# A change to a kernel

A Trainium2 kernel in Tile for eight cores. Each change is traced through the code before it is run; then its result is given, and at the end why.

## The inputs

From the reference program:

~~~python
kernel_name = 'mk_conv_preact_d1_conv_nhwc256_de0d3d'
~~~

The reference program's inputs, by name, type and shape, before any split over the cores:

~~~text
x: bfloat16 [4, 64, 64, 256]
L0_conv_coarse: bfloat16 [4, 32, 32, 256]
L0_conv_attend_w: bfloat16 [256, 256]
L0_conv_select_w: bfloat16 [256, 256]
L0_conv_offset_w: bfloat16 [512, 512]
L0_conv_om_w: bfloat16 [3, 3, 512, 216]
L0_conv_om_b: bfloat16 [216]
L0_conv_dcn_w: bfloat16 [3, 3, 256, 256]
L0_conv_dcn_b: bfloat16 [256]
~~~

## The kernel

This version passes the check below.

~~~python
from contextlib import ExitStack
import ml_dtypes
import numpy as np
import concourse.bass as bass
import concourse.tile as tile
from concourse import mybir
from concourse.libnrt import (
    PhysicalAddress,
    get_dma_mask_from_physical,
    logical_to_physical_core_id,
)
BF = mybir.dt.bfloat16
F32 = mybir.dt.float32
U16 = mybir.dt.uint16
ALU = mybir.AluOpType
ACTF = mybir.ActivationFunctionType
PSUM = bass.MemoryType.PSUM
SP = mybir.EngineType.SP
POOL = mybir.EngineType.Pool
H = W = 64
C = 256
NG, NK = 8, 9
GK = NG * NK
HALF_ROWS = 32
TROWS, TCOLS = 50, 42
REACH = 8
WROWS = 24
WIN = WROWS * TCOLS
IDX_MAX = 22 * TCOLS + 40
FCOLS = 66
FMAX = 64 * FCOLS + 64
MAGIC = 12582912.0
NBLK = 8
OMS = 216 // 8
UPC = 6 * 64 + 6 * 32
def input_shard_spec():
    b = ("core_a", "core_b")
    return {
        "x": (b, None, None, None),
        "L0_conv_coarse": (b, None, None, None),
        "L0_conv_om_w": (None, None, None, ("core_a", "core_b", "hbm")),
    }
def _consts():
    bf = ml_dtypes.bfloat16
    p = np.arange(128)
    eye = np.eye(128, dtype=np.float32)
    perm = (p[:, None] == ((p % 8) * 16 + p // 8)[None, :]).astype(np.float32)
    mats = np.concatenate([eye, -TCOLS * perm, -perm], axis=1).astype(bf)
    hx = np.zeros((32, 64), np.float32)
    for u in range(64):
        i = u // 2
        o = i - 1 if u % 2 == 0 else i + 1
        hx[i, u] += 0.75
        hx[min(max(o, 0), 31), u] += 0.25
    def up_matrix(shift, lo, hi, first):
        m = np.zeros((4, 32, 6, 64), np.float32)
        n = np.zeros((4, 32, 6, 32), np.float32)
        for j in range(6):
            u = shift + j
            if u < lo or u >= hi:
                continue
            i = u // 2
            o = i - 1 if u % 2 == 0 else i + 1
            if lo == 0:
                o = min(max(o, 0), 31)
            for row, wt in ((i, 0.75), (o, 0.25)):
                m[row - first, :, j, :] += wt * hx
                n[row - first, :, j, :] += wt * np.eye(32, dtype=np.float32)
        return np.concatenate([m.reshape(128, 384), n.reshape(128, 192)], axis=1)
    mid = up_matrix(1 + 2 * 8, -100, 200, 8)
    ups = np.zeros((2, 2, 128, UPC), np.float32)
    ups[0, 0] = up_matrix(-3, 0, 64, 0)
    ups[1, 0] = mid
    ups[0, 1] = mid
    ups[1, 1] = up_matrix(32 + 27, 0, 64, 28)
    ups = np.concatenate([np.stack([mid, mid])[:, None], ups], axis=1)
    ups = ups.transpose(0, 2, 1, 3).reshape(2, 128, 3 * UPC).astype(bf)
    tab = np.zeros((2, 128, 20), np.float32)
    for h in range(2):
        for q in range(8):
            tab[h, :, q] = 32 * h + 4 * q + p // 32 + 1
        for s in range(2):
            tab[h, :, 8 + s] = 32 * s + p % 32 + 1
        tab[h, :, 10] = h
        tab[h, :, 11] = 1 - h
        ky = np.minimum(p // 8, 8) // 3 - 1
        for blk in range(8):
            rb, s = blk // 2, blk % 2
            start = 32 * h + 8 * rb + ky - REACH
            colbase = -1 if s == 0 else 23
            tab[h, :, 12 + blk] = IDX_MAX - ((63 - start) * TCOLS + 63 - colbase)
    grp = (p[:, None] // 8 == p[None, :] // 8).astype(np.float32) / (8.0 * H * W)
    kc = np.zeros((1, 216), np.float32)
    for ch in range(144):
        k = (ch // 2) % 9
        kc[0, ch] = (k // 3 - 1) if ch % 2 == 0 else (k % 3 - 1)
    hup = np.zeros((4, 32, 3, 2, 4, 32), np.float32)
    for kx in range(3):
        for sd in range(2):
            for c in range(32):
                u = 32 * sd + c + kx - 1
                if 0 <= u < 64:
                    for r in range(4):
                        hup[r, :, kx, sd, r, c] = hx[:, u]
    pair = np.zeros((8, 128, 8), np.float32)
    for r in range(8):
        pair[r, :, r // 2 * 2 : r // 2 * 2 + 2] = 1.0
    return mats, ups, tab, grp, kc.astype(bf), pair, hup.reshape(128, 768).astype(bf)
def kernel(tc, ins, outs):
    nc = tc.nc
    V, A, P, T, S = nc.vector, nc.scalar, nc.gpsimd, nc.tensor, nc.sync
    x, coarse = ins["x"], ins["L0_conv_coarse"]
    out = outs[0]
    mats_np, ups_np, tab_np, grp_np, kc_np, pair_np, hup_np = _consts()
    mats_d = nc.inline_tensor(mats_np, name="c_mats")
    ups_d = nc.inline_tensor(ups_np, name="c_ups")
    tab_d = nc.inline_tensor(tab_np, name="c_tab")
    grp_d = nc.inline_tensor(grp_np, name="c_grp")
    pair_d = nc.inline_tensor(pair_np, name="c_pair")
    hup_d = nc.inline_tensor(hup_np, name="c_hup")
    kc_d = nc.inline_tensor(kc_np, name="c_kc")
    group = [list(range(8))]
    recv = nc.dram_tensor("recv", [4, H, W, C], BF, kind="Internal")
    recv_far = nc.dram_tensor("recv_far", [4, H, W, C], BF, kind="Internal")
    iscr = [nc.dram_tensor(f"iscr{b}", [GK, 16, 32], U16, kind="Internal") for b in range(NBLK)]
    spid = S.partition_id()
    h = S.snap(spid % 2)
    with ExitStack() as top:
        const = top.enter_context(tc.tile_pool(name="const", bufs=1))
        wk = top.enter_context(tc.tile_pool(name="wk", bufs=1))
        wp3 = top.enter_context(tc.tile_pool(name="wp3", bufs=1))
        psp = top.enter_context(tc.tile_pool(name="psp", bufs=1, space=PSUM))
        mats = const.tile([128, 384], BF, name="mats")
        ident, mrow, mcol = mats[:, 0:128], mats[:, 128:256], mats[:, 256:384]
        tab = const.tile([128, 20], F32, name="tab")
        brow = const.tile([128, 216], BF, name="brow")
        ones = const.tile([128, 128], BF, name="ones")
        dcnb = const.tile([128, 2], BF, name="dcnb")
        sel = const.tile([128, 2, C], BF, name="sel")
        tabs = [
            const.tile([128, TROWS, TCOLS, 2], BF, name="tabL"),
            const.tile([128, TROWS, TCOLS, 2], BF, name="tabR"),
        ]
        Wf = const.tile([128, 2, 8, 2 * 9 * OMS], BF, name="Wf")
        Wd = const.tile([128, 9, 2, C], BF, name="Wd")
        xs = const.tile([128, 3, 2, 2, 34, 32], BF, name="xs")
        cv = const.tile([128, 2, 34, 32], BF, name="cv")
        zs = const.tile([128, 8, 8, 3, OMS], BF, name="zs")
        hup = const.tile([128, 3, 2, 128], BF, name="hup")
        fcx = const.tile([128, 16, C], BF, name="fcx")
        small = const.tile([128, 64], F32, name="small")
        reach = const.tile([128, 2 * NBLK], F32, name="reach")
        reachs = const.tile([128, 8, 1], F32, name="reachs")
        reach1 = const.tile([128, 1], F32, name="reach1")
        far = const.tile([128, 1], BF, name="far")
        farn = const.tile([128, 1], mybir.dt.int32, name="farn")
        def bank(name="ps"):
            return psp.tile([128, 512], F32, name=name, tag="ps", bufs=3)
        def zhalf(q, half, z):
            n = 0
            for c in range(2):
                for ky in range(3):
                    l = cv[:, c, 4 * q + ky : 4 * q + ky + 4, :].rearrange("p r c -> p (r c)")
                    w0 = (c * 9 + 3 * ky) * OMS
                    T.matmul(
                        z[:, 0 : 12 * OMS],
                        l,
                        Wf[:, 1, 4 * half : 4 * half + 4, w0 : w0 + 3 * OMS],
                        start=n == 0,
                        stop=n == 5,
                    )
                    n += 1
            A.copy(zs[:, q, 4 * half : 4 * half + 4].rearrange("p r k m -> p (r k m)"), z[:, 0 : 12 * OMS])
        def zquad(q):
            for half in range(2):
                zhalf(q, half, bank("z"))
        def conv_tile(b, t, om):
            rb, s = b // 2, b % 2
            o = om[:, t, 0:216]
            T.matmul(o, ones[:], brow[:], start=True, stop=False)
            for kx in range(3):
                T.matmul(o, hup[:, kx, s, :], zs[:, 2 * rb + t, :, kx, :], start=False, stop=False)
            for kt in range(2):
                for k in range(9):
                    r = 8 * rb + 4 * t + k // 3
                    l = xs[:, k % 3, kt, s, r : r + 4, :].rearrange("p r c -> p (r c)")
                    w0 = (kt * 9 + k) * OMS
                    T.matmul(o, l, Wf[:, 0, :, w0 : w0 + OMS], start=False, stop=kt == 1 and k == 8)
        def new_om():
            return psp.tile([128, 2, 256], F32, name="om", tag="om", bufs=2)
        class Prep:
            def __init__(self, b, om, whole=None):
                self.b, self.om, self.whole = b, om, whole
            def farthest(self):
                for i in range(2):
                    past = wk.tile([128, 2, 144], BF, name="past")
                    A.activation(
                        past[:],
                        self.om[:, :, 0:144],
                        ACTF.Relu,
                        bias=small[:, 40:41],
                        scale=1.0 - 2 * i,
                        accum_out=reach[:, 2 * self.b + i : 2 * self.b + i + 1],
                    )
            def coords_u(self, t):
                b, om = self.b, self.om
                rb, s = b // 2, b % 2
                if t == 0:
                    self.u = wk.tile([128, 2, GK, 2], F32, name="u")
                uv = self.u[:].rearrange("p t (k g) y -> p t k g y", g=NG)
                q = om[:, t, 0:144].rearrange("p (g k y) -> p k g y", k=NK, y=2)
                A.activation(uv[:, t, :, :, 0], q[:, :, :, 0], ACTF.Relu, bias=tab[:, 2 * rb + t : 2 * rb + t + 1])
                A.activation(uv[:, t, :, :, 1], q[:, :, :, 1], ACTF.Relu, bias=tab[:, 8 + s : 9 + s])
            def coords_v(self):
                self.v = wk.tile([128, 2, GK, 2], F32, name="v")
                A.activation(self.v[:], self.u[:], ACTF.Relu, bias=small[:, 32:33], scale=-1.0)
                self.m = wk.tile([128, 2, GK], BF, name="m")
                A.activation(
                    self.m[:].rearrange("p t (k g) -> p t k g", g=NG),
                    self.om[:, :, 144:216].rearrange("p t (g k) -> p t k g", k=NK),
                    ACTF.Sigmoid,
                )
            def coords(self):
                self.coords_u(0)
                self.coords_u(1)
                self.coords_v()
            def round(self):
                r = wk.tile([128, 2, GK, 2], F32, name="r")
                V.tensor_scalar(r[:], self.v[:], -0.5, MAGIC, ALU.add, ALU.add)
                self.nn = wk.tile([128, 2, 2, GK], BF, name="nn")
                A.activation(
                    self.nn[:].rearrange("p t y e -> p t e y"), r[:], ACTF.Identity, bias=small[:, 33:34]
                )
            def index(self):
                b, nn, row = self.b, self.nn, mrow
                origin, top = tab[0:GK, 12 + b : 13 + b], 35
                if self.whole is not None:
                    row, origin, top = self.whole, small[0:GK, 39:40], 37
                ip = bank("ip")
                for t in range(2):
                    o = ip[0:GK, 0:256].rearrange("p (l h) -> p l h", h=16)[:, :, 8 * t : 8 * t + 8]
                    T.matmul(o, nn[:, t, 0], row, start=True, stop=False)
                    T.matmul(o, nn[:, t, 1], mcol, start=False, stop=True)
                sidx = wk.tile([GK, 16, 16], F32, name="sidx")
                A.activation(
                    sidx[:],
                    ip[0:GK, 0:256].rearrange("p (l h) -> p l h", h=16),
                    ACTF.Relu,
                    bias=origin,
                    scale=-1.0,
                )
                self.ixt = wk.tile([GK, 16, 2, 16], U16, name="ixt")
                for y in range(2):
                    A.activation(
                        self.ixt[:, :, y], sidx[:], ACTF.Relu, bias=small[0:GK, top + y : top + y + 1], scale=-1.0
                    )
            def index_store(self):
                S.dma_start(out=iscr[self.b][:], in_=self.ixt[:].rearrange("e l y i -> e l (y i)"))
            def index_direct(self, lo, hi):
                if lo == 0:
                    self.ix = wk.tile([128, NK, 32], U16, name="ix", bufs=2)
                for k in range(lo, hi):
                    S.dma_start(
                        out=self.ix[:, k, :], in_=self.ixt[NG * k : NG * k + NG].rearrange("g l y i -> g l (y i)")
                    )
            def index_load(self):
                b = self.b
                self.ix = wk.tile([128, NK, 32], U16, name="ix", bufs=2)
                S.dma_start(out=self.ix[:], in_=iscr[b][:].rearrange("(k g) l i -> (g l) k i", g=NG))
            def frac(self):
                self.fr = wk.tile([128, 2, 2, GK], BF, name="fr")
                nv = self.nn[:].rearrange("p t y e -> p t e y")
                V.tensor_tensor(self.fr[:].rearrange("p t y e -> p t e y"), self.v[:], nv, ALU.subtract)
            def wy0(self):
                self.wy = wk.tile([128, 2, 2, GK], BF, name="wy")
                V.tensor_tensor(self.wy[:, :, 0], self.m[:], self.fr[:, :, 0], ALU.mult)
            def wy1(self):
                V.tensor_tensor(self.wy[:, :, 1], self.m[:], self.wy[:, :, 0], ALU.subtract)
            def w40(self):
                self.w4 = wk.tile([128, 2, 2, 2, GK], BF, name="w4")
                fx = self.fr[:, :, 1].unsqueeze(2).broadcast_to([128, 2, 2, GK])
                V.tensor_tensor(self.w4[:, :, 0], self.wy[:], fx, ALU.mult)
            def w41(self):
                V.tensor_tensor(self.w4[:, :, 1], self.wy[:], self.w4[:, :, 0], ALU.subtract)
            def weights(self):
                self.frac()
                self.wy0()
                self.wy1()
                self.w40()
                self.w41()
            def weights_t(self, both=False):
                self.wT = wk.tile([GK, 2, 512, 2], BF, name="wT", bufs=2)
                for y in range(2):
                    wp = bank("wp")
                    for xx in range(2):
                        for t in range(2):
                            o = wp[0:GK].rearrange("p (n x) -> p n x", x=2)[:, 128 * t : 128 * t + 128, xx]
                            T.matmul(o, self.w4[:, t, xx, y], ident, start=True, stop=True)
                    (V.tensor_copy if both and y else A.copy)(
                        self.wT[:, y], wp[0:GK].unsqueeze(2).broadcast_to([GK, 512, 2])
                    )
        def load_x(b):
            for t in range(2):
                r = 8 * (b // 2) + 4 * t
                S.dma_start(
                    out=fcx[:, 2 * b + t, :],
                    in_=x[0, bass.ds(h * 32 + r, 4), 32 * (b % 2) : 32 * (b % 2) + 32, :],
                )
        preps = {}
        w3s = {}
        def load_w(j, q=S):
            b, k3 = j // 3, j % 3
            if b >= NBLK:
                return
            w3 = w3s[j] = wp3.tile([128, 3, 2048], BF, name="w3", bufs=3)
            wT = preps[b].wT
            for kk in range(3):
                k = 3 * k3 + kk
                q.dma_start(
                    out=w3[:, kk],
                    in_=wT[NG * k : NG * k + NG]
                    .rearrange("g y n d -> g (y n d)")
                    .unsqueeze(1)
                    .broadcast_to([NG, 16, 2048]),
                )
        with ExitStack() as st:
            sp = st.enter_context(tc.tile_pool(name="start", bufs=1))
            attw = sp.tile([128, 2, C], BF, name="attw")
            offx = sp.tile([128, 2, 512], BF, name="offx")
            offc = sp.tile([128, 2, 512], BF, name="offc")
            omw = sp.tile([128, 9, 4 * OMS], BF, name="omw")
            wmine = sp.tile([128, 2, 2 * 9 * OMS], BF, name="wmine")
            selT = sp.tile([128, 2, C], BF, name="selT")
            grp = sp.tile([128, 128], F32, name="grp")
            mfb = sp.tile([128, 2], BF, name="mfb")
            part = sp.tile([128, 4], F32, name="part")
            parts = sp.tile([128, 8, 4], F32, name="parts")
            picked = sp.tile([128, 4, 8], F32, name="picked")
            pair = sp.tile([128, 8], F32, name="pair")
            xo = sp.tile([128, 16, 258], BF, name="xo")
            xh = sp.tile([128, C], BF, name="xh")
            sp.tile([128, 1312], BF, name="pad")
            xT = sp.tile([128, 2, 34, W], BF, name="xT")
            dg = sp.tile([128, 2, 128], F32, name="dg")
            AT = sp.tile([128, 4, 512], BF, name="AT")
            cg = sp.tile([128, 9, C], BF, name="cg")
            sp.tile([128, 1500], BF, name="pad2")
            ups = sp.tile([128, 3, UPC], BF, name="ups")
            manual = tc.manual_schedule(
                engines={mybir.EngineType.PE, mybir.EngineType.DVE, SP, mybir.EngineType.Activation, POOL}
            )
            st.enter_context(manual)
            V.memset(ones[:], 1.0)
            V.memset(brow[:], 0.0)
            V.memset(small[:, 32:33], 65.0)
            V.memset(small[:, 33:34], -MAGIC)
            V.memset(small[:, 40:41], 1.0 - REACH)
            V.memset(small[:, 22:24], -0.5)
            V.memset(small[:, 35:36], float(IDX_MAX))
            V.memset(small[:, 36:37], float(IDX_MAX + TCOLS))
            V.memset(xo[:, :, 0:1], 1.0)
            V.memset(xo[:, :, 257:258], 1.0)
            P.memset(xs[:, 0, :, 0, :, 0:1], 0.0)
            P.memset(xs[:, 2, :, 1, :, 31:32], 0.0)
            P.memset(tabs[0][:, :, 0, :], 0.0)
            P.memset(tabs[1][:, :, 41, :], 0.0)
            offw = ins["L0_conv_offset_w"]
            base = [(11, 0), (14, 0), (16, 1), (16, 4), (16, 7), (16, 10), (15, 13), (12, 16), (9, 19)]
            def load_coarse(g):
                mul, off = base[g]
                S.dma_start(
                    out=cgt(g),
                    in_=coarse[0, bass.ds(h * mul + off, 4), :, :].rearrange("r w c -> (r w) c"),
                )
            def cgt(g):
                return late[:, g - 3, :] if g in (3, 4) else cg[:, g, :]
            def load_ups(v):
                S.dma_start(
                    out=ups[:, v],
                    in_=ups_d[bass.ds(h, 1), :, v * UPC : v * UPC + UPC].rearrange("o p n -> (o p) n"),
                )
            S.dma_start(out=sel[:], in_=ins["L0_conv_select_w"].rearrange("(t p) f -> p t f", p=128))
            A.dma_start(out=mats[:], in_=mats_d[:, :])
            S.dma_start(out=offx[:], in_=offw[0:256, :].rearrange("(t p) f -> p t f", p=128))
            A.dma_start(out=omw[:], in_=ins["L0_conv_om_w"].rearrange("a b (p m) f -> p (a b) (m f)", m=4))
            S.dma_start(out=offc[:], in_=offw[256:512, :].rearrange("(p t) f -> p t f", t=2))
            S.dma_start(out=xh[:], in_=x[0, 31:33, :, :].rearrange("r w c -> (r w) c"))
            xown = x[0, bass.ds(h * 32, 32), :, :].rearrange("(i r) w c -> (r w) i c", r=2)
            for j in range(2):
                S.dma_start(out=xo[:, 8 * j : 8 * j + 8, 1:257], in_=xown[:, 8 * j : 8 * j + 8, :])
            A.activation(small[:, 34:35], small[:, 32:33], ACTF.Sigmoid)
            load_coarse(1)
            load_ups(1)
            load_coarse(2)
            load_ups(0)
            S.dma_start(out=tab[:], in_=tab_d[bass.ds(h, 1), :, :].rearrange("o p c -> (o p) c"))
            S.dma_start(out=pair[:], in_=pair_d[bass.ds(spid, 1), :, :].rearrange("o p c -> (o p) c"))
            load_coarse(0)
            S.dma_start(out=grp[:], in_=grp_d[:, :])
            S.dma_start(out=attw[:], in_=ins["L0_conv_attend_w"].rearrange("(t p) f -> p t f", p=128))
            S.dma_start(out=brow[0:1, :], in_=ins["L0_conv_om_b"][:].unsqueeze(0))
            S.dma_start(out=brow[1:2, :], in_=kc_d[:, :])
            S.dma_start(out=hup[:], in_=hup_d[:, :].rearrange("p (k s c) -> p k s c", k=3, s=2))
            S.dma_start(out=dcnb[:], in_=ins["L0_conv_dcn_b"].rearrange("(h p) -> p h", p=128))
            for f in range(2):
                ps = bank()
                for c in range(2):
                    T.matmul(ps[:, c * 128 : c * 128 + 128], sel[:, c, f * 128 : f * 128 + 128], ident, start=True, stop=True)
                V.tensor_copy(selT[:, f, :], ps[:, 0:256])
            for m in range(4):
                ps = bank()
                for f in range(2):
                    T.matmul(ps[:, 0:256], offx[:, f, m:512:4], selT[:, f, :], start=f == 0, stop=f == 1)
                (A.copy if m % 2 else V.tensor_copy)(AT[:, m, 0:256], ps[:, 0:256])
            with tc.collective(replica_groups=group, shared_outs=[Wf[:], parts[:]], sems=3) as wcc:
                for half in range(2):
                    if half == 1:
                        for m in range(4):
                            ps = bank()
                            for c in range(2):
                                T.matmul(
                                    ps[:, c * 128 : c * 128 + 128], offc[:, c, m:512:4], ident, start=True, stop=True
                                )
                            if m % 2:
                                A.mul(AT[:, m, 256:512], ps[:, 0:256], 2.0)
                            else:
                                V.tensor_scalar(AT[:, m, 256:512], ps[:, 0:256], 2.0, None, ALU.mult)
                    for c in range(2):
                        kt = 2 * half + c
                        ps = bank()
                        for m in range(4):
                            T.matmul(
                                ps[:, 0 : 9 * OMS],
                                AT[:, m, kt * 128 : kt * 128 + 128],
                                omw[:, :, m * OMS : m * OMS + OMS],
                                start=m == 0,
                                stop=m == 3,
                            )
                        (A.copy if c else V.tensor_copy)(
                            wmine[:, half, c * 9 * OMS : (c + 1) * 9 * OMS], ps[:, 0 : 9 * OMS]
                        )
                    wcc.remote_dma_broadcast_einops(
                        Wf[:, half], wmine[:, half], remote_sem=wcc.sems[half], repeat="R p f -> S p R f"
                    )
                def table(g, later=None):
                    v = {1: 1, 6: 2}.get(g, 0)
                    nr = 6 if g < 8 else 2
                    r0 = 6 * g
                    msk = tab[:, 10:11] if g == 0 else tab[:, 11:12] if g >= 7 else None
                    for c in range(2):
                        ps = bank()
                        T.matmul(ps[:, 0 : nr * 64], cgt(g)[:, c:C:2], ups[:, v, 0 : nr * 64], start=True, stop=True)
                        psv = ps[:, 0 : nr * 64].rearrange("p (r w) -> p r w", w=W)
                        o = tabs[0][:, r0 : r0 + nr, 1:42, c]
                        i = psv[:, :, 0:41]
                        if msk is None:
                            A.copy(o, i)
                        else:
                            A.activation(o, i, ACTF.Copy, scale=msk)
                        if later is None:
                            right(r0, nr, c, psv, msk)
                        else:
                            later.append((r0, nr, c, psv, msk))
                def right(r0, nr, c, psv, msk):
                    o = tabs[1][:, r0 : r0 + nr, 0:41, c]
                    i = psv[:, :, 23:64]
                    if msk is None:
                        V.tensor_copy(o, i)
                    else:
                        V.tensor_scalar(o, i, msk, None, ALU.mult)
                def vertical(g):
                    v = {1: 1, 6: 2}.get(g, 0)
                    r0 = 6 * g - 8
                    lo = max(-r0, 0)
                    ps = bank()
                    for c in range(2):
                        T.matmul(ps[:, 192 * c : 192 * c + 192], cgt(g)[:, c:C:2], ups[:, v, 384:UPC], start=True, stop=True)
                    A.copy(
                        cv[:, :, r0 + lo : r0 + 6, :],
                        ps[:, 0:384].rearrange("p (t r w) -> p t r w", t=2, w=32)[:, :, lo:6, :],
                    )
                gram = [psp.tile([128, 512], F32, name=f"gram{c}", tag="dp", bufs=2) for c in range(2)]
                def stats(t, i, first, last):
                    T.matmul(gram[0][:, 0:129], t[:, i, 1:129], t[:, i, 0:129], start=first, stop=last)
                    T.matmul(gram[1][:, 0:129], t[:, i, 129:257], t[:, i, 129:258], start=first, stop=last)
                ps = bank()
                for c in range(2):
                    T.matmul(ps[:, c * 128 : c * 128 + 128], xh[:, c * 128 : c * 128 + 128], ident, start=True, stop=True)
                for c in range(2):
                    V.tensor_copy(
                        xT[:, c, 0:34:33, :], ps[:, c * 128 : c * 128 + 128].rearrange("p (r w) -> p r w", w=W)
                    )
                for i2 in range(8):
                    ps = bank()
                    for q in range(2):
                        i = 2 * i2 + q
                        stats(xo, i, i == 0, i == 15)
                        for c in range(2):
                            T.matmul(
                                ps[:, c * 256 + q * 128 : c * 256 + q * 128 + 128],
                                xo[:, i, 1 + c * 128 : 129 + c * 128],
                                ident,
                                start=True,
                                stop=True,
                            )
                    for c in range(2):
                        (A.copy if c else V.tensor_copy)(
                            xT[:, c, 4 * i2 + 1 : 4 * i2 + 5, :],
                            ps[:, c * 256 : c * 256 + 256].rearrange("p (r w) -> p r w", w=W),
                        )
                for c in range(2):
                    d = 1 - c
                    V.tensor_tensor(dg[:, c], gram[c][:, d : d + 128], ident, ALU.mult)
                    A.copy(part[:, c : c + 1], gram[c][:, 128 * c : 128 * c + 1])
                for c in range(2):
                    V.tensor_reduce(part[:, 2 + c : 3 + c], dg[:, c], axis=mybir.AxisListType.X, op=ALU.add)
                wcc.remote_dma_broadcast_einops(parts[:], part[:], remote_sem=wcc.sems[2], repeat="R p f -> S p R f")
                vertical(1)
                vertical(2)
                dg2 = sp.tile([128, 2, 128], F32, name="dg")
                late = dg2[:].rearrange("p a b -> p (a b)").bitcast(BF).rearrange("p (g c) -> p g c", g=2)
                for g in (3, 4, 5):
                    load_coarse(g)
                load_ups(2)
                for g in (6, 7, 8):
                    load_coarse(g)
                for m in range(3):
                    S.dma_start(
                        out=Wd[:, 3 * m : 3 * m + 3],
                        in_=ins["L0_conv_dcn_w"][m].rearrange("k (p t) f -> p k t f", t=2),
                    )
            for half in (1, 0):
                wcc.wait_inc(wcc.sems[half], 16, acquire=[Wf[:, half]])
            wcc.wait_inc(wcc.sems[2], 16, acquire=[parts[:]])
            table(0)
            tr = []
            table(1, tr)
            zb = [psp.tile([128, 512], F32, name=f"z{n}", tag="dp", bufs=2) for n in range(2)]
            zb += [new_om().rearrange("p t c -> p (t c)") for n in range(2)]
            zhalf(0, 0, zb[0])
            V.tensor_tensor(
                picked[:],
                parts[:].rearrange("p r v -> p v r"),
                pair[:].unsqueeze(1).broadcast_to([128, 4, 8]),
                ALU.mult,
            )
            V.tensor_reduce(small[:, 0:4], picked[:], axis=mybir.AxisListType.X, op=ALU.add)
            pst = psp.tile([128, 2, C], F32, name="pst", tag="f", bufs=1).rearrange("p t c -> p (t c)")
            T.matmul(pst[:, 0:4], grp[:], small[:, 0:4], start=True, stop=True)
            mg, ex2 = small[:, 4:6], small[:, 6:8]
            zhalf(0, 1, zb[1])
            zhalf(1, 0, zb[2])
            V.tensor_copy(small[:, 4:8], pst[:, 0:4])
            var, rstd, mf, sg = small[:, 8:10], small[:, 10:12], small[:, 12:14], small[:, 14:16]
            sc, nb = small[:, 16:18], small[:, 18:20]
            V.tensor_tensor(var, mg, mg, ALU.mult)
            V.tensor_tensor(var, ex2, var, ALU.subtract)
            V.tensor_scalar(var, var, 1e-5, None, ALU.add)
            P.tensor_tensor(rstd, var, small[:, 22:24], ALU.pow)
            V.scalar_tensor_tensor(mf, small[:, 0:2], 1.0 / (H * W), mg, ALU.mult, ALU.subtract)
            V.tensor_tensor(mfb[:], mf, rstd, ALU.mult)
            for o in range(2):
                for c in range(2):
                    T.matmul(pst[:, 4 + o : 5 + o], attw[:, c, o * 128 : o * 128 + 128], mfb[:, c : c + 1], start=c == 0, stop=c == 1)
            zhalf(1, 1, zb[3])
            om0, om1 = new_om(), new_om()
            p0, p1 = preps[0], preps[1] = Prep(0, om0), Prep(1, om1)
            A.activation(sg, pst[:, 4:6], ACTF.Sigmoid)
            V.scalar_tensor_tensor(sc, sg, 1.0, rstd, ALU.add, ALU.mult)
            V.scalar_tensor_tensor(nb, mg, -1.0, sc, ALU.mult, ALU.mult)
            def normalized(s, c, lo, hi, eng):
                for kx in (1, 0, 2):
                    a = 32 * s + kx - 1
                    a0, a1 = max(a, 0), min(a + 32, 64)
                    o = xs[:, kx, c, s, lo:hi, a0 - a : a1 - a]
                    i = xT[:, c, lo:hi, a0:a1]
                    if eng is A:
                        A.activation(o, i, ACTF.Identity, bias=nb[:, c : c + 1], scale=sc[:, c : c + 1])
                    else:
                        eng.tensor_scalar(o, i, sc[:, c : c + 1], nb[:, c : c + 1], ALU.mult, ALU.add)
                if lo == 0 or hi == 34:
                    row, msk = (0, 10) if lo == 0 else (33, 11)
                    hv = xs[:, :, c, s, row, :]
                    if eng is A:
                        A.mul(hv, hv, tab[:, msk : msk + 1])
                    else:
                        eng.tensor_scalar(hv, hv, tab[:, msk : msk + 1], None, ALU.mult)
            normalized(0, 0, 0, 6, V)
            normalized(0, 1, 0, 6, A)
            normalized(1, 1, 0, 10, P)
            normalized(0, 0, 6, 10, V)
            normalized(0, 1, 6, 10, A)
            normalized(0, 1, 10, 34, P)
            normalized(1, 1, 10, 34, P)
            conv_tile(0, 0, om0)
            normalized(1, 0, 0, 10, V)
            for r in tr:
                right(*r)
            table(2)
            conv_tile(0, 1, om0)
            normalized(0, 0, 10, 34, V)
            p0.coords()
            table(3)
            p0.round()
            conv_tile(1, 0, om1)
            table(4)
            p0.index()
            p0.index_direct(0, 3)
            p0.weights()
            p0.weights_t(True)
            load_w(0, A)
            p0.index_direct(3, 9)
            load_w(1)
            load_w(2)
            table(5)
            table(6)
            table(7)
            table(8)
            normalized(1, 0, 10, 34, V)
            p0.farthest()
            conv_tile(1, 1, om1)
            for g in (3, 4, 5, 6):
                vertical(g)
            V.tensor_copy(small[:, 24:26], dcnb[:])
            p1.coords()
            p1.farthest()
            zquad(2)
        with ExitStack() as st:
            gp = st.enter_context(tc.tile_pool(name="gp", bufs=1, reuse_waits="tile"))
            depth = 3
            def gather(b, k3, whole=None):
                rb, s = b // 2, b % 2
                g3 = gp.tile([128, 3, 2048], BF, name="g3", bufs=depth)
                for kk in range(3):
                    k = 3 * k3 + kk
                    if whole is None:
                        r0 = (8 * rb + k // 3) * TCOLS
                        words = tabs[s][:].rearrange("p r c e -> p (r c e)").bitcast(F32)[:, r0 : r0 + WIN]
                    else:
                        words = whole[:].rearrange("p r c e -> p (r c e)").bitcast(F32)
                    P.indirect_copy(
                        g3[:, kk].bitcast(F32).rearrange("p (n e) -> p n e", e=2),
                        words.rearrange("p (n e) -> p n e", e=2),
                        preps[b].ix[:, k, :],
                        True,
                    )
                return g3
            def blend_taps(g3, w3):
                s3 = gp.tile([128, 3, 1024], BF, name="s3", bufs=depth)
                for kk in range(3):
                    V.tensor_tensor(g3[:, kk], g3[:, kk], w3[:, kk], ALU.mult)
                    V.tensor_tensor(s3[:, kk], g3[:, kk, 0:1024], g3[:, kk, 1024:2048], ALU.add)
                return s3
            def blend(g3, w3, xsum, between=None, between2=None):
                V.tensor_tensor(g3[:], g3[:], w3[:], ALU.mult)
                if between:
                    between()
                s3 = gp.tile([128, 3, 1024], BF, name="s3", bufs=depth)
                if xsum:
                    V.tensor_tensor(g3[:, :, 0:1024], g3[:, :, 0:1024], g3[:, :, 1024:2048], ALU.add)
                    if between2:
                        between2()
                    gv = g3[:, :, 0:1024].rearrange("p k (n x e) -> p k n x e", x=2, e=2)
                    o = s3[:, :, 0:512].rearrange("p k (n e) -> p k n e", e=2)
                    V.tensor_tensor(o, gv[:, :, :, 0], gv[:, :, :, 1], ALU.add)
                else:
                    V.tensor_tensor(s3[:], g3[:, :, 0:1024], g3[:, :, 1024:2048], ALU.add)
                return s3
            def dcn(dp, s3, k3, xsum):
                n = 1 if xsum else 2
                for kk in range(3):
                    for e in range(2):
                        for half in range(2):
                            for xx in range(n):
                                T.matmul(
                                    dp[:, half, :],
                                    Wd[:, 3 * k3 + kk, e, half * 128 : half * 128 + 128],
                                    s3[:, kk, 2 * xx + e : 512 * n : 2 * n],
                                    start=(k3 + kk + e + half + xx == 0),
                                    stop=(k3 == 2 and kk == 2 and e == 1 and half == 1 and xx == n - 1),
                                )
            def relu(dp):
                rr = wk.tile([128, 2, C], BF, name="rr", bufs=2)
                for half in range(2):
                    A.activation(rr[:, half], dp[:, half], ACTF.Relu, bias=small[:, 24 + half : 25 + half])
                return rr
            def base(b):
                rb, s = b // 2, b % 2
                f = psp.tile([128, 2, C], F32, name="f", tag="f", bufs=1)
                for t in range(2):
                    r = 8 * rb + 4 * t + 1
                    for c in range(2):
                        l = xs[:, 1, c, s, r : r + 4, :].rearrange("p r c -> p (r c)")
                        T.matmul(f[:, t], l, sel[:, c, :], start=t + c == 0, stop=False)
                    T.matmul(f[:, t], ident, fcx[:, 2 * b + t, :], start=False, stop=False)
                return f
            def finish(b, f, rr):
                for t in range(2):
                    for half in range(2):
                        T.matmul(
                            f[:, t, half * 128 : half * 128 + 128],
                            rr[:, half, 128 * t : 128 * t + 128],
                            ident,
                            start=False,
                            stop=t + half == 2,
                        )
                A.copy(fcx[:, 2 * b : 2 * b + 2], f[:])
            def rect(dram, bi, h0, b):
                rb, s = b // 2, b % 2
                return dram[
                    bi, 32 * h0 + 8 * rb : 32 * h0 + 8 * rb + 8, 32 * s : 32 * s + 32, :
                ].rearrange("(t r) w c -> r w t c", t=2)
            def rows_of(dram, b):
                rb, s = b // 2, b % 2
                return dram[:].rearrange("b (h r) w c -> (b h) r w c", h=2)[1:8, 8 * rb : 8 * rb + 8, 32 * s : 32 * s + 32, :]
            def send(cc, j, blocks, late=(), recv=recv):
                for arm in tc.SwitchCoreId([POOL], n=128):
                    me = arm.logical % 8
                    root = arm.logical - me
                    if me == 0:
                        if j == 0:
                            cc.wait_entry_barrier(synchronizes=[recv[:]])
                        total = sum(
                            bin(get_dma_mask_from_physical(logical_to_physical_core_id(root + q), arm.pa.phys)).count("1")
                            for q in range(1, 8)
                        )
                        if blocks:
                            cc.wait_inc(cc.sems[j], total * len(blocks), acquire=[rows_of(recv, b) for b in blocks])
                        for b in late:
                            P.dma_start(out=rows_of(out, b), in_=rows_of(recv, b))
                        continue
                    phys = logical_to_physical_core_id(root)
                    pa = PhysicalAddress.from_phys(phys)
                    mask = get_dma_mask_from_physical(arm.pa.phys, phys)
                    for b in blocks:
                        cc.remote_dma(
                            rect(recv, me // 2, me % 2, b),
                            fcx[:, 2 * b : 2 * b + 2, :],
                            remote_sem=cc.sems[j],
                            pid=pa.pnc,
                            routing_id=pa.rid,
                            dma_engine_mask=mask,
                        )
                for b in blocks:
                    for t in range(2):
                        r = 8 * (b // 2) + 4 * t
                        S.dma_start(out=out[0, r : r + 4, 32 * (b % 2) : 32 * (b % 2) + 32, :], in_=fcx[:, 2 * b + t, :])
            sends = {b: ([b - 1], [b - 2] if b > 1 else []) for b in range(1, 7)}
            sends[7] = ([6], [5, 6])
            engines = {mybir.EngineType.PE, mybir.EngineType.DVE, SP, mybir.EngineType.Activation, POOL}
            with tc.collective(replica_groups=group, shared_outs=[recv[:], reachs[:]], sems=9) as cc:
                with tc.manual_schedule(engines=engines):
                    om = new_om()
                    conv_tile(2, 0, om)
                    zquad(3)
                    last = None
                    load_x(0)
                    nsent = 0
                    for b in range(NBLK):
                        dp = psp.tile([128, 2, C], F32, name="dp", tag="dp", bufs=2)
                        nxt = None
                        prv = preps.get(b + 1)
                        xsum = (False, b < NBLK - 2, False)
                        if b + 2 < NBLK:
                            conv_tile(b + 2, 1, om)
                            nxt = preps[b + 2] = Prep(b + 2, om)
                            if b:
                                nxt.coords()
                        g3 = gather(b, 0)
                        if b == 0:
                            s3 = blend_taps(g3, w3s[0])
                            p1.round()
                            p1.index()
                            p1.index_store()
                            p1.index_load()
                            p1.frac()
                            p1.wy0()
                            p1.wy1()
                            p1.w40()
                            nxt.coords()
                        else:
                            s3 = blend(g3, w3s[3 * b], xsum[0], prv.w40 if prv else None)
                        if b + 1 < NBLK:
                            load_x(b + 1)
                        if prv:
                            prv.w41()
                        if last:
                            finish(*last)
                        if prv:
                            prv.weights_t()
                        load_w(3 * b + 3)
                        dcn(dp, s3, 0, xsum[0])
                        if nxt:
                            nxt.farthest()
                        g3 = gather(b, 1)
                        s3 = blend(g3, w3s[3 * b + 1], xsum[1], None, nxt.round if nxt else None)
                        load_w(3 * b + 4)
                        dcn(dp, s3, 1, xsum[1])
                        if b + 4 < 8:
                            zquad(b + 4)
                        if nxt:
                            nxt.index()
                            nxt.index_store()
                        if b + 3 < NBLK:
                            om = new_om()
                            conv_tile(b + 3, 0, om)
                        f = base(b)
                        g3 = gather(b, 2)
                        if b in sends:
                            send(cc, nsent, *sends[b])
                            nsent += 1
                        if b == 6:
                            V.tensor_reduce(reach1[:], reach[:], axis=mybir.AxisListType.X, op=ALU.max)
                            cc.remote_dma_broadcast_einops(
                                reachs[:], reach1[:], remote_sem=cc.sems[8], repeat="R p f -> S p R f"
                            )
                        if b == NBLK - 1:
                            s3 = blend_taps(g3, w3s[3 * b + 2])
                        else:
                            s3 = blend(g3, w3s[3 * b + 2], xsum[2], nxt.frac if nxt else None)
                        load_w(3 * b + 5)
                        if nxt:
                            nxt.index_load()
                            nxt.wy0()
                            nxt.wy1()
                        dcn(dp, s3, 2, xsum[2])
                        last = (b, f, relu(dp))
                    finish(*last)
                    send(cc, nsent, [7], [7])
                    cc.wait_inc(cc.sems[8], 16, acquire=[reachs[:]])
                    V.tensor_reduce(reach1[:], reachs[:].rearrange("p r o -> p (r o)"), axis=mybir.AxisListType.X, op=ALU.max)
                    V.tensor_scalar(far[:], reach1[:], 0.0, None, ALU.is_gt)
                    ps = bank()
                    T.matmul(ps[:, 0:1], ones[:], far[:], start=True, stop=True)
                    A.copy(farn[:], ps[:, 0:1])
        with ExitStack() as st:
            gp = st.enter_context(tc.tile_pool(name="far", bufs=1))
            depth = 1
            anyfar = nc.values_load(farn[0:1, 0:1], min_val=0, max_val=128)
            with tc.If(anyfar > 0):
                rowf = gp.tile([128, 128], BF, name="rowf")
                tabw = gp.tile([128, FCOLS, FCOLS, 2], BF, name="tabw")
                cgw = gp.tile([128, 12, C], BF, name="cgw")
                upw = gp.tile([128, 3, 384], BF, name="upw")
                V.tensor_scalar(rowf[:], mrow, FCOLS / TCOLS, None, ALU.mult)
                V.memset(small[:, 39:40], 0.0)
                V.memset(small[:, 37:38], float(FMAX))
                V.memset(small[:, 38:39], float(FMAX + FCOLS))
                V.memset(tabw[:, :, 0:66:65, :], 0.0)
                for v, hh in ((0, 0), (1, 0), (2, 1)):
                    S.dma_start(out=upw[:, v], in_=ups_d[hh, :, v * UPC : v * UPC + 384])
                firsts = [0] + list(range(1, 29, 3)) + [28]
                for g, f0 in enumerate(firsts):
                    S.dma_start(out=cgw[:, g], in_=coarse[0, f0 : f0 + 4, :, :].rearrange("r w c -> (r w) c"))
                    v = {0: 1, 11: 2}.get(g, 0)
                    j0, j1, r0 = {0: (2, 6, 0), 11: (4, 6, 64)}.get(g, (0, 6, 2 * f0 + 2))
                    for c in range(2):
                        ps = bank()
                        T.matmul(ps[:, 0:384], cgw[:, g, c:C:2], upw[:, v], start=True, stop=True)
                        V.tensor_copy(
                            tabw[:, r0 : r0 + j1 - j0, 1:65, c],
                            ps[:, 64 * j0 : 64 * j1].rearrange("p (r w) -> p r w", w=W),
                        )
                for b in range(NBLK):
                    om = new_om()
                    conv_tile(b, 0, om)
                    conv_tile(b, 1, om)
                    p = preps[b] = Prep(b, om, rowf[:])
                    p.coords()
                    p.round()
                    p.index()
                    p.index_store()
                    p.index_load()
                    p.weights()
                    p.weights_t()
                    load_x(b)
                    f = base(b)
                    dp = psp.tile([128, 2, C], F32, name="dp", tag="dp", bufs=2)
                    for k3 in range(3):
                        load_w(3 * b + k3)
                        dcn(dp, blend(gather(b, k3, tabw), w3s[3 * b + k3], False), k3, False)
                    finish(b, f, relu(dp))
                with tc.collective(replica_groups=group, shared_outs=[recv_far[:]], sems=1) as cc:
                    send(cc, 0, list(range(NBLK)), list(range(NBLK)), recv_far)
~~~

## The check

Each version is built for the chip and then run in the instruction-level simulator with its race detector on. The run must end, and the outputs must be finite and agree with the reference within bounds. A version can fail by a data race, a semaphore race, a deadlock, NaN or inf, wrong values, a read of memory that it has not written, or a refusal by the build. The simulator fills memory that was never written with NaN and refuses most reads of bytes that still belong to an earlier tile. Tile gives a tile its slot at its first write; tiles of one tag take their slots in the order in which the code first writes them, while other ready work may be reordered; a deadlock over slots is found when the kernel is built. The race detector takes semaphore waits and drains, with what follows from them, as order. Queue order serves between TensorE's matmuls and transposes, except in the row-tile case below; on another engine it does not order a compute instruction's write after an earlier compute instruction's read, whatever the distance. It also counts as data races, when nothing orders them, two engines on one PSUM bank and 32-partition quadrant, reads included; two matmuls from different row tiles of one tiling mode into one bank and quadrant; and two Pool instructions in which different Q7 cores both read or both write the same 16 partitions, the cores being counted from each operand's start partition. A wait on an engine's compute instruction covers its earlier compute instructions. Most reads of SBUF or PSUM bytes last written under another tensor's name are refused, padding included.

## Change 1, to the kernel above

~~~diff
--- before.py
+++ after.py
@@ -256,17 +256,18 @@
                     )
             def index_store(self):
                 S.dma_start(out=iscr[self.b][:], in_=self.ixt[:].rearrange("e l y i -> e l (y i)"))
-            def index_direct(self, lo, hi):
+            def index_direct(self, n):
+                self.ix = wk.tile([128, NK, 32], U16, name="ix", bufs=2)
+                for k in range(n):
+                    S.dma_start(
+                        out=self.ix[:, k, :], in_=self.ixt[NG * k : NG * k + NG].rearrange("g l y i -> g l (y i)")
+                    )
+            def index_load(self, lo=0):
                 if lo == 0:
                     self.ix = wk.tile([128, NK, 32], U16, name="ix", bufs=2)
-                for k in range(lo, hi):
-                    S.dma_start(
-                        out=self.ix[:, k, :], in_=self.ixt[NG * k : NG * k + NG].rearrange("g l y i -> g l (y i)")
-                    )
-            def index_load(self):
-                b = self.b
-                self.ix = wk.tile([128, NK, 32], U16, name="ix", bufs=2)
-                S.dma_start(out=self.ix[:], in_=iscr[b][:].rearrange("(k g) l i -> (g l) k i", g=NG))
+                S.dma_start(
+                    out=self.ix[:, lo:], in_=iscr[self.b][NG * lo :].rearrange("(k g) l i -> (g l) k i", g=NG)
+                )
             def frac(self):
                 self.fr = wk.tile([128, 2, 2, GK], BF, name="fr")
                 nv = self.nn[:].rearrange("p t y e -> p t e y")
@@ -308,7 +309,7 @@
                 )
         preps = {}
         w3s = {}
-        def load_w(j, q=S):
+        def load_w(j):
             b, k3 = j // 3, j % 3
             if b >= NBLK:
                 return
@@ -316,7 +317,7 @@
             wT = preps[b].wT
             for kk in range(3):
                 k = 3 * k3 + kk
-                q.dma_start(
+                S.dma_start(
                     out=w3[:, kk],
                     in_=wT[NG * k : NG * k + NG]
                     .rearrange("g y n d -> g (y n d)")
@@ -339,12 +340,12 @@
             pair = sp.tile([128, 8], F32, name="pair")
             xo = sp.tile([128, 16, 258], BF, name="xo")
             xh = sp.tile([128, C], BF, name="xh")
-            sp.tile([128, 1312], BF, name="pad")
+            sp.tile([128, 2480], BF, name="pad")
             xT = sp.tile([128, 2, 34, W], BF, name="xT")
             dg = sp.tile([128, 2, 128], F32, name="dg")
             AT = sp.tile([128, 4, 512], BF, name="AT")
+            sp.tile([128, 2304], BF, name="pad2")
             cg = sp.tile([128, 9, C], BF, name="cg")
-            sp.tile([128, 1500], BF, name="pad2")
             ups = sp.tile([128, 3, UPC], BF, name="ups")
             manual = tc.manual_schedule(
                 engines={mybir.EngineType.PE, mybir.EngineType.DVE, SP, mybir.EngineType.Activation, POOL}
@@ -562,10 +563,10 @@
             for o in range(2):
                 for c in range(2):
                     T.matmul(pst[:, 4 + o : 5 + o], attw[:, c, o * 128 : o * 128 + 128], mfb[:, c : c + 1], start=c == 0, stop=c == 1)
+            A.activation(sg, pst[:, 4:6], ACTF.Sigmoid)
             zhalf(1, 1, zb[3])
             om0, om1 = new_om(), new_om()
             p0, p1 = preps[0], preps[1] = Prep(0, om0), Prep(1, om1)
-            A.activation(sg, pst[:, 4:6], ACTF.Sigmoid)
             V.scalar_tensor_tensor(sc, sg, 1.0, rstd, ALU.add, ALU.mult)
             V.scalar_tensor_tensor(nb, mg, -1.0, sc, ALU.mult, ALU.mult)
             def normalized(s, c, lo, hi, eng):
@@ -605,11 +606,12 @@
             conv_tile(1, 0, om1)
             table(4)
             p0.index()
-            p0.index_direct(0, 3)
+            p0.index_direct(3)
+            p0.index_store()
             p0.weights()
             p0.weights_t(True)
-            load_w(0, A)
-            p0.index_direct(3, 9)
+            load_w(0)
+            p0.index_load(3)
             load_w(1)
             load_w(2)
             table(5)
@@ -625,6 +627,7 @@
             p1.coords()
             p1.farthest()
             zquad(2)
+            zquad(3)
         with ExitStack() as st:
             gp = st.enter_context(tc.tile_pool(name="gp", bufs=1, reuse_waits="tile"))
             depth = 3
@@ -645,11 +648,13 @@
                         True,
                     )
                 return g3
-            def blend_taps(g3, w3):
+            def blend_taps(g3, w3, between=None):
                 s3 = gp.tile([128, 3, 1024], BF, name="s3", bufs=depth)
                 for kk in range(3):
                     V.tensor_tensor(g3[:, kk], g3[:, kk], w3[:, kk], ALU.mult)
                     V.tensor_tensor(s3[:, kk], g3[:, kk, 0:1024], g3[:, kk, 1024:2048], ALU.add)
+                    if kk == 1 and between:
+                        between()
                 return s3
             def blend(g3, w3, xsum, between=None, between2=None):
                 V.tensor_tensor(g3[:], g3[:], w3[:], ALU.mult)
@@ -750,9 +755,6 @@
             engines = {mybir.EngineType.PE, mybir.EngineType.DVE, SP, mybir.EngineType.Activation, POOL}
             with tc.collective(replica_groups=group, shared_outs=[recv[:], reachs[:]], sems=9) as cc:
                 with tc.manual_schedule(engines=engines):
-                    om = new_om()
-                    conv_tile(2, 0, om)
-                    zquad(3)
                     last = None
                     load_x(0)
                     nsent = 0
@@ -761,24 +763,26 @@
                         nxt = None
                         prv = preps.get(b + 1)
                         xsum = (False, b < NBLK - 2, False)
+                        g3 = gather(b, 0)
+                        if b == 0:
+                            s3 = blend_taps(g3, w3s[0], p1.round)
+                            p1.index()
+                            p1.index_store()
+                            p1.index_load()
+                            om = new_om()
+                            conv_tile(2, 0, om)
                         if b + 2 < NBLK:
                             conv_tile(b + 2, 1, om)
                             nxt = preps[b + 2] = Prep(b + 2, om)
-                            if b:
-                                nxt.coords()
-                        g3 = gather(b, 0)
                         if b == 0:
-                            s3 = blend_taps(g3, w3s[0])
-                            p1.round()
-                            p1.index()
-                            p1.index_store()
-                            p1.index_load()
                             p1.frac()
                             p1.wy0()
                             p1.wy1()
                             p1.w40()
                             nxt.coords()
                         else:
+                            if nxt:
+                                nxt.coords()
                             s3 = blend(g3, w3s[3 * b], xsum[0], prv.w40 if prv else None)
                         if b + 1 < NBLK:
                             load_x(b + 1)
~~~

### Trace

**1. Hunks in order.**
- `index_direct(n)` now always makes `ix` and copies taps 0..n-1. `index_load(lo=0)` makes `ix` only when `lo == 0` and loads `iscr[self.b][NG * lo :]` into `ix[:, lo:]`.
- `load_w(j)` loses `q`; every broadcast goes on SP.
- Start pool: `pad` 1312 to 2480 elements; `pad2` 1500 to 2304, moved ahead of `cg`.
- The Sigmoid into `sg` moves ahead of `zhalf(1, 1, zb[3])`.
- Block 0: `index_direct(3)`, `index_store()`, weights, `load_w(0)`, `index_load(3)`.
- `zquad(3)` moves to the end of the start section.
- `blend_taps` gets `between`, called after tap 1.
- The first `new_om()` and `conv_tile(2, 0, om)` move inside trip b=0, behind `p1.index`; `gather(b, 0)` moves ahead of `conv_tile(b + 2, 1, om)`; `nxt.coords()` moves behind it.

**2. Shapes of the split index load.** With lo=3, NG*lo is 24, so `iscr[0][24:]` is [48, 16, 32]. Under `"(k g) l i -> (g l) k i"` with g=8, k is 6, and g (stride 512) merges with l (16 of stride 32). The source is [128, 6, 32] and `ix[:, 3:]` is [128, 6, 32]. Source row 24 is tap 3, group 0, which lands at `ix[:, 3]`. With lo=0 the expression is the old one in full. Partitions stay in dim 0 on the SBUF side, and both sides are U16, so SP performs no cast.

**3. Is every byte of p0's `ix` written before it is read?** Taps 0, 1 and 2 come from `self.ixt[NG * k : NG * k + NG]` and taps 3 to 8 from DRAM. `index_load(3)` skips the `tile()` call, so both parts land in the one tile. `iscr[0]` is stored whole by `index_store()` before `index_load(3)`. The Trainium skill's DMA page warns that two DMAs on one queue are not ordered by the queue; the dependency here is a store to and load from the same dram tensor through Tile, which tracks the RAW and sets the semaphore wait. Gathers (0,0), (0,1), (0,2) read taps 0–2, 3–5, 6–8. Covered.

**4. Slots of `ix` and `ixt`.** `ix` has bufs=2: p0 takes slot 0, p1 slot 1, p2 slot 0 after `gather(0, 2)`. `ixt` has one slot; p1's write in `p1.index()` waits for the three direct DMAs and the store of p0. None of those waits on p1.

**5. Can SP block itself?** The SP order is direct 0–2, store, `load_w(0)`, `index_load(3)`, `load_w(1)`, `load_w(2)`. `load_w(0)` waits for `wT`, written by `A.copy` for y=0 and `V.tensor_copy` for y=1. Those need w4 matmuls, which need `nn`, `v` and `m`, and no `ix`. The load of taps 3–8 is merely later. The three `w3` slots are fresh. No cycle.

**6. Callers of the changed signatures.** `load_w` is called with one argument everywhere left. `index_direct(3)` has one caller. The far branch's `p.index_load()` uses lo=0 and makes its own tile.

**7. Space in the start region.** In bytes per partition, padded to 32: through `pair` 10912, `xo` ends 19168, `xh` 19680, `pad` (4960) 24640, `xT` (8704) 33344, `dg` 34368, `AT` 38464, `pad2` (4608) 43072, `cg` 47680, `ups` (3456) 51136. The gp pool needs 3·12288 + 3·6144 = 55296, which is larger, and it is unchanged. Const, wk and wp3 come to about 95232 + 20640 + 36864 = 152736. The peak is therefore gp's, about 208032, under about 212,800 by about 4,800 and the same as before the change; the start section peaks near 203872. It fits.

**8. Does the moved layout expose reused bytes?** g3 slots are [0, 12288), [12288, 24576), [24576, 36864). Slot 1 now ends before `xT`; slot 2 covers `xT`, `dg`/`late` and part of `AT`. s3 slot 0 is [36864, 43008), over `AT` and `pad2` only; slot 1 overlaps `cg` and `ups`. Every reader of those tiles is traced before the gp tiles, and the new tile's first write waits on the release of overlapped ones. g3 and s3 are fully written before they are read, so old names do not show through. The pads are never read.

**9. The Sigmoid.** `pst[:, 4:6]` is written by the two attend accumulations just above, and `sg` is bound as `small[:, 14:16]` earlier. The following `zhalf(1, 1, zb[3])` writes an om bank, not the f bank, so there is no collision with the ScalarE read. `sc` still reads `sg` afterwards.

**10. `zquad(3)` early.** It reads cv rows 12 to 17. `vertical(3)` to `vertical(6)` are traced before it and reach row 33. Its banks come from tag ps with three slots, each released by an `A.copy`. `conv_tile(2, 1)` reads `zs[:, 3]`, written by then.

**11. Trip b=0, per engine.** P: gather(0,0). V: tap 0 multiply and add, tap 1 multiply and add, p1's `r`, then tap 2. A: `nn`, then the index activations. T: p1 index matmuls, then conv(2,0), conv(2,1). T waits on `nn`, A on V, V on the gather and `w3s[0]`; those depend on instructions traced earlier. Could the gather need something behind the stalled A or T? It needs `tabs` and p0's `ix` only, both queued before. No loop closes.

**12. The om slots.** `zb[2]` and `zb[3]` release to om0 and om1. The tile for block 2 takes om0's slot after p0's coords and farthest, both in the start section. Block 3's takes om1's after `p1.farthest()`. `om` is bound in b=0 before `conv_tile(b + 2, 1, om)`; later trips use the one made at `b + 3 < NBLK`. Within a bank the t=0 group ends before the t=1 `start=True`, so the clearing of bits costs nothing.

**13. Single-slot tiles.** At b=0 p1's `frac`, `wy0`, `wy1` read `v` and `m` before `nxt.coords()` rewrites them. `r` and `nn` of p0 were last read by `p0.index` and `p0.frac`. At b=3, coords of block 5 writes `u`, `v`, `m`; block 4's `frac`, `wy0` and `wy1` ran in trip 2, and `w40` reads `wy` and `fr` only. At b=7, `nxt` and `prv` are None and `blend_taps` gets no `between`. No stale read.

**14. Weighing.** The changes are mostly reordering that keeps each tile's producer ahead of its readers, and no semaphore count in the collectives moves. The riskiest new access is the partial read of `iscr[0]` into `ix[:, 3:]`; `p0.index_store()` ahead of `p0.index_load(3)` closes it. The remaining doubt lies in the shifted overlays of gp on the start pool. The forecast is that the version passes.

Verdict before the run: it passes the check (chance of passing: 90 in 100).

### Result

The version passed the check.

## Why change 1 passed

A near version read memory that it had not written, or went out of bounds:

~~~text
concourse.bass_interp.WorkerFailure: Worker process crashed during simulation: 1 (exit code 1), 2 (exit code 1), 3 (exit code 1), 4 (exit code 1), 5 (exit code 1), 6 (exit code 1), 7 (exit code 1), 8 (exit code 1)
Worker 1 raised RuntimeError: Attempt to read data for sbuf tensor zs_120 (id: 18) accessed memory that's uninitialized
(The other workers' errors are in this exception's `raised`, and on stderr.)
~~~

From that version to this one:

~~~diff
--- before.py
+++ after.py
@@ -628,4 +628,5 @@
             p1.farthest()
             zquad(2)
+            zquad(3)
         with ExitStack() as st:
             gp = st.enter_context(tc.tile_pool(name="gp", bufs=1, reuse_waits="tile"))
@@ -755,6 +756,4 @@
             with tc.collective(replica_groups=group, shared_outs=[recv[:], reachs[:]], sems=9) as cc:
                 with tc.manual_schedule(engines=engines):
-                    om = new_om()
-                    conv_tile(2, 0, om)
                     last = None
                     load_x(0)
@@ -765,9 +764,4 @@
                         prv = preps.get(b + 1)
                         xsum = (False, b < NBLK - 2, False)
-                        if b + 2 < NBLK:
-                            conv_tile(b + 2, 1, om)
-                            nxt = preps[b + 2] = Prep(b + 2, om)
-                            if b:
-                                nxt.coords()
                         g3 = gather(b, 0)
                         if b == 0:
@@ -776,4 +770,10 @@
                             p1.index_store()
                             p1.index_load()
+                            om = new_om()
+                            conv_tile(2, 0, om)
+                        if b + 2 < NBLK:
+                            conv_tile(b + 2, 1, om)
+                            nxt = preps[b + 2] = Prep(b + 2, om)
+                        if b == 0:
                             p1.frac()
                             p1.wy0()
@@ -781,6 +781,7 @@
                             p1.w40()
                             nxt.coords()
-                            zquad(3)
                         else:
+                            if nxt:
+                                nxt.coords()
                             s3 = blend(g3, w3s[3 * b], xsum[0], prv.w40 if prv else None)
                         if b + 1 < NBLK:
~~~

The most breakable place is the read of `zs` by block 2's second conv tile. `conv_tile(b, t, om)` takes `zs[:, 2 * rb + t, :, kx, :]`. Block 2 has rb=1, so t=0 reads `zs[:, 2]` and t=1 reads `zs[:, 3]`. Before the loop, `zhalf` fills q=0 and 1 and `zquad(2)` fills 2; slice 3 comes only from `zquad(3)`.

Here `zquad(3)` stands right after `zquad(2)` in the start section, ahead of the loop and both block-2 conv tiles. Its own input, `cv` rows 12 to 17, comes from `vertical(3)` (rows 10 to 15) and `vertical(4)` (16 to 21), traced earlier.

The near version had `zquad(3)` in trip 0 after `nxt.coords()`, behind `conv_tile(b + 2, 1, om)`. Its message names `zs_120` as uninitialized. It does not name the slice, but the code leaves only `zs[:, 3]`: every other slice is written before a conv tile reads it.

The deciding rule is the message's and the check's: most reads of SBUF or PSUM bytes need an earlier write of those bytes under the same tensor's name. The dependency comes from the code's index. In the original kernel `zquad(3)` stood before the loop, which protected the same read.

On a chip. No chip run of this version is shown, and a pass in the simulator leaves that open.

The trace in hindsight. The forecast was right. Step 10 decided it: `zquad(3)` runs before conv_tile(2, 1) reads `zs[:, 3]`, though step 14 ranked the `iscr[0]` load as riskier.

Step 11 is false in "It needs `tabs` and p0's `ix` only": the gather also writes `g3`, whose slot waits for start tiles it overlaps; their readers were traced earlier.

Step 13 is false in "`r` and `nn` of p0 were last read by `p0.index` and `p0.frac`": `r` is last read by the Identity activation inside `round`.

Step 8 is false in "g3 and s3 are fully written before they are read" where `xsum` is true: there the adds fill only columns 0 to 511 of each tap of `s3`, which are also the only ones that `dcn` reads.

The byte sums of step 7 recount correctly. Step 8's overlay addresses rest on a guessed pool layout; the pass settles that doubt for the simulator, not the exact addresses.

To carry over. When a tile producer such as `zquad(q)` or its reader is moved in a manually scheduled kernel, work out the slice index each reader takes in its first trip and check that the slice's writer is traced earlier.
